# A change to a kernel

A Trainium2 kernel in raw Bass. Each change is traced through the code before it is run; then its result is given, and at the end why.

## The inputs

From the reference program:

~~~python
kernel_name = 'mk_gnn_preln_d1_gnn_r64_00b106'
_drawn_inputs = setup_inputs
def setup_inputs(seed: int=0):
    np.random.seed(seed)
    _w = jnp.asarray
    def _rec_inputs():
        import jax
        import jax.numpy as jnp
        _gk = jax.random.key(seed)
        x = -0.0003713 + 1 * jax.random.normal(jax.random.fold_in(_gk, 1), (100000, 128), jnp.float32)
        src = jax.random.randint(jax.random.fold_in(_gk, 2), (25000,), 0, 100000, jnp.int32)
        dst = jnp.minimum((100000 * jax.random.uniform(jax.random.fold_in(_gk, 3), (25000,)) ** 2.0).astype(jnp.int32), 99999)
        _o = jnp.argsort(dst, stable=True)
        src = src[_o]
        dst = dst[_o]
        return (x, src, dst)
    x, src, dst = _rec_inputs()
    def _L0_gnn_setup():
        import jax, jax.numpy as jnp
        import numpy as np
        N = 100000
        E = 15625
        D_IN = 128
        D_OUT = 128
        key = jax.random.key(seed)
        ks = jax.random.split(key, 6)
        ego_embedding = jax.random.normal(ks[0], (N, D_IN), dtype=jnp.float32)
        norm = jax.random.uniform(ks[1], (N, 1), dtype=jnp.float32)
        src = jax.random.randint(ks[2], (E,), 0, N, dtype=jnp.int32)
        dst = jax.random.randint(ks[3], (E,), 0, N, dtype=jnp.int32)
        s = 1.0 / np.sqrt(D_IN)
        W1 = jax.random.uniform(ks[4], (D_IN, D_OUT), dtype=jnp.float32, minval=-s, maxval=s)
        W2 = jax.random.uniform(ks[5], (D_IN, D_OUT), dtype=jnp.float32, minval=-s, maxval=s)
        return {'ego_embedding': ego_embedding, 'norm': norm, 'src': src, 'dst': dst, 'W1': W1, 'W2': W2}
    _L0_gnn_all = _L0_gnn_setup()
    _L0_gnn_in = {k: v for k, v in _L0_gnn_all.items() if k in ('W1', 'W2')}
    del _L0_gnn_all
    return {'x': x, 'src': src, 'dst': dst, 'L0_gnn_W1': _L0_gnn_in['W1'], 'L0_gnn_W2': _L0_gnn_in['W2']}
def setup_inputs(seed=0):
    import zlib
    import numpy as np
    out = dict(_drawn_inputs(seed))
    spreads = {}
    factors = {'L0_gnn_W2': 3.703}
    for name, (base, spread) in spreads.items():
        noise = np.random.default_rng([zlib.crc32(name.encode()), seed]).standard_normal(out[name].shape)
        drawn = base * np.exp(spread * noise) if base else spread * noise
        out[name] = jnp.asarray(drawn.astype(out[name].dtype))
    for name, factor in factors.items():
        out[name] = (out[name] * factor).astype(out[name].dtype)
    return out
~~~

## The kernel

This version passes the check below. Parts that the changes do not touch are left out, as marked.

~~~python
from contextlib import ExitStack
import numpy as np
import concourse.bass as bass
from concourse import mybir
ALU = mybir.AluOpType
ACT = mybir.ActivationFunctionType
AX = mybir.AxisListType
F32 = mybir.dt.float32
F16 = mybir.dt.float16
BF16 = mybir.dt.bfloat16
I32 = mybir.dt.int32
P = 128
D = 128
EPS = 1e-5
NORM_MIN = 1e-12
SLOPE = 0.2
TD = 16
TE = 4
TS = TD + 2 * TE
NQ = TD // 4
BUFS = 4
XBUFS = 6
DBUFS = 6
SBUFS = 3
UN = 12
class Step:
    def __init__(self, blk, r):
        self.blk, self.r = blk, r
    def __call__(self, d=0):
        return self.blk * UN + (self.r + d)
    def buf(self, d=0, n=BUFS):
        return (self.r + d) % n
    def dma(self, d=0, per=1, n=BUFS):
        return (self.blk * (UN // n) + ((self.r + d) // n + 1)) * (16 * per)
def gnn_preln_kernel(nc, x, src, dst, W1, W2, out):
    N = x.shape[0]
    E = src.shape[0]
    CH = P * TD
    STEPS = -(-N // CH)
    G = STEPS * TE
    assert G * P >= E and D == x.shape[1]
    LASTP = (N - (STEPS - 1) * CH) // TD
    assert (STEPS - 1) * CH + LASTP * TD == N
    Q = G // 2
    QW = 2 * P
    QF = E // QW
    QR = E - QF * QW
    assert QF == Q - 1 and 0 < QR < QW
    RW = G
    RL = E - (P - 1) * RW
    assert 0 < RL <= RW and 2 * RW + TE <= 512
    BEYOND = 1 << 17
    assert N < BEYOND
    PAD = float(1 << 20)
    AHEAD = 3
    LOOPS = (STEPS - 1 - AHEAD) // UN
    srcd = nc.dram_tensor("src_rows", [Q, QW], F32).ap()
    nfd = nc.dram_tensor("same_segment", [Q, QW], BF16).ap()
    GP = G * P
    CW = 4 * P
    padded = nc.dram_tensor("padded_edges", [2, GP], I32).ap()
    sdst = nc.dram_tensor("sorted_dst", [GP + 2, 1], I32).ap()
    ssrc = nc.dram_tensor("sorted_src", [GP + 2, 1], I32).ap()
    flagd = nc.dram_tensor("late_flag", [1, 1], I32).ap()
    lated = nc.dram_tensor("edge_rows", [Q * P, 2 * D], F32).ap()
    with ExitStack() as ctx:
        def sb(name, shape, dt=F32):
            return ctx.enter_context(nc.sbuf_tensor(name, shape, dt))
        def sem(name):
            return ctx.enter_context(nc.semaphore(name))
        def sems(name, n=BUFS):
            return [sem(f"{name}{i}") for i in range(n)]
# ... lines 73 to 83 left out
        xin = sb("xin", [P, DBUFS, TD * D])
        ybuf = sb("ybuf", [P, BUFS, TD * D])
        xo = sb("xo", [P, 2, TD * D])
        ct = sb("ct", [P, 2, 4 * D])
        xs = sb("xs", [P, XBUFS, TE, D])
        xd = sb("xd", [P, XBUFS, TE, D])
        srow = sb("srow", [P, BUFS, TE * P])
        ge = sb("ge", [P, 2, 2, TE * P], F16)
# ... lines 92 to 103 left out
        prod = sb("prod", [P, 2, TE * P])
        msg = sb("msg", [P, 2, TE * D])
        ye = sb("ye", [P, BUFS, TE * D])
        oe = sb("oe", [P, BUFS, TE, D])
        bst = sb("bst", [P, SBUFS, TS * 3])
        mean = bst[:, :, 1::3]
        m2 = bst[:, :, 2::3]
        guard = sb("guard", [P, DBUFS, TD + TE])
        sd = sb("sd", [P, 2 * TE])
        rs = sb("rs", [P, 2, 2 * TE])
        scs = sb("scs", [P, 2, 2 * TE])
        bia = sb("bia", [P, 2, 2 * TE])
        ss = sb("ss", [P, BUFS, TD + TE])
        d2 = sb("d2", [P, TD + 3 * TE])
        dd = sb("dd", [P, TD + 3 * TE])
        rd = sb("rd", [P, TD + 3 * TE])
        junk = sb("junk", [P, TD + TE, D], BF16)
        cjk = sb("cjk", [P, TE, RW], BF16)
        idx = sb("idx", [P, STEPS, 3, 2, 2], I32)
        idl = sb("idl", [P, Q, 2], I32)
        nd = sb("nd", [P, Q, 2])
        stage = sb("stage", [P, XBUFS, 2 * TE], I32)
        sstage = sb("sstage", [P, BUFS, TE], I32)
        lstage = sb("lstage", [P, 2, 2], I32)
        nf16 = sb("nf16", [Q, QW], BF16)
        rowi = sb("rowi", [Q, 2], I32)
        lim = sb("lim", [Q, 1])
        endc = sb("endc", [Q, 7])
        flr = sb("flr", [Q, 1])
        fli = sb("fli", [1, 1], I32)
        ucol = sb("ucol", [Q, 1])
        umax = sb("umax", [1, 1])
        ufli = sb("ufli", [1, 1], I32)
        lrow = sb("lrow", [P, 2, 2 * D])
        nat = xo[0:Q, 1, 0:5 * QW].bitcast(I32).rearrange("q (a w) -> q a w", a=5)
        natf = xo[0:Q, 0, :].rearrange("q (a w) -> q a w", a=8)
        df, nf, nl, cloc, fsm, flf, onesq, ioq = (ye[0:Q, k // 2, k % 2 * QW:(k % 2 + 1) * QW] for k in range(8))
        rows = ybuf[0:1, 0, 0:9 * P].rearrange("o (r p) -> o r p", r=9)
        iotai = oe[:, 0, :, :].rearrange("p t f -> p (t f)")[:, 0:QW].bitcast(I32)
        fdp = xo[:, 1, 5 * QW:5 * QW + 2 * RW].bitcast(I32).rearrange("p (a w) -> p a w", a=2)
        fdd = xo[:, 1, 5 * QW + 2 * RW:5 * QW + 3 * RW].bitcast(I32)
        masks = xin[:, 0, :].rearrange("p (k w) -> p k w", k=4)
        crow, crowf, cjunk, cio = (xin[:, 1, k * CW:(k + 1) * CW] for k in range(4))
        cioi = xin[:, 2, 0:CW].bitcast(I32)
        crowi = crow.bitcast(I32)
        place = xin[:, 2, CW:CW + 1].bitcast(I32)
        placek = xin[:, 2, CW + 1:CW + 5]
        tie = xin[:, 2, CW + 5:CW + 9]
        guardi = xin[0:1, 2, CW + 9:CW + 10].bitcast(I32)
        thr, dcf, cacc, rank = (xin[:, 2, 3 * P * 2 + k * G:3 * P * 2 + (k + 1) * G] for k in range(4))
        ecol = xin[:, 3, 0:3 * G].bitcast(I32).rearrange("p (g c) -> p g c", c=3)
        estage = xin[:, 3, 3 * G:3 * G + 6].bitcast(I32).rearrange("p (b c) -> p b c", b=2)
        pt = ctx.enter_context(nc.psum_tensor("pt", [P, 2, 512], F32))
        pu = ctx.enter_context(nc.psum_tensor("pu", [P, 2, 512], F32))
        pe_s = ctx.enter_context(nc.psum_tensor("pe_s", [P, 512], F32))
        pe_d = ctx.enter_context(nc.psum_tensor("pe_d", [P, 512], F32))
        pe_m = ctx.enter_context(nc.psum_tensor("pe_m", [P, 512], F32))
        pe_x = ctx.enter_context(nc.psum_tensor("pe_x", [P, 512], F32))
# ... lines 162 to 213 left out
        out_stored = sems("out_stored")
        late_stored = sems("late_stored")
        scattered = sems("scattered")
        staged = sem("staged")
        sstaged = sem("sstaged")
# ... lines 219 to 224 left out
        sd_ready = sem("sd_ready")
        rs_chain = sem("rs_chain")
        affine_ready = sem("affine_ready")
        relu_done = sem("relu_done")
        et_done = sem("et_done")
        sum_done = sem("sum_done")
        scan_done = sem("scan_done")
        prod_done = sem("prod_done")
        em_done = sem("em_done")
        msg_done = sem("msg_done")
        ye_done = sem("ye_done")
        t_done = sem("t_done")
        t_evac = sem("t_evac")
        m_done = sem("m_done")
        u_evac = sem("u_evac")
        y_done = sem("y_done")
        ss_done = sem("ss_done")
        d2_ready = sem("d2_ready")
        dd_ready = sem("dd_ready")
        rd_ready = sem("rd_ready")
        f_done = sem("f_done")
        late_got = sems("late_got", 2)
        late_put = sem("late_put")
        lstaged = sem("lstaged")
        def steps(eng, do, last):
            for i in range(UN):
                do(Step(0, i), i)
            with eng.Fori(1, LOOPS) as blk:
                for r in range(UN):
                    do(Step(blk, r), None)
            for i in range(LOOPS * UN, last + 1):
                do(Step(LOOPS, i - LOOPS * UN), i)
        def has(i, d):
            return i is None or 0 <= i + d < STEPS
        def whole(n):
            return [(0, n // 16 * 16), (n // 16 * 16, n)] if n % 16 else [(0, n)]
        def chunk(t, s, i, d):
            if i is not None and i + d == STEPS - 1:
                return t[(STEPS - 1) * CH:N, :].rearrange("(p t) f -> p (t f)", t=TD), whole(LASTP)
            return t[bass.ds(s(d) * CH, CH), :].rearrange("(p t) f -> p (t f)", t=TD), whole(P)
        def more(i, d):
            return 16 * (len(whole(LASTP)) - 1) if i is not None and i + d == STEPS - 1 else 0
        block = ctx.enter_context(nc.Block())
        @block.sync
        def _(sp):
            sp.dma_start(w1[:], W1).then_inc(s_w, 16)
            sp.dma_start(w2[:], W2).then_inc(s_w, 16)
            sp.wait_ge(s_filled, 1)
            flat = lambda t, a, b, q: t[a:b].rearrange("(q w) -> q w", q=q)
            for row, shift in ((0, 0), (2, 1), (3, None)):
                rows_of = flat(src, 0, QF * QW, QF) if shift is None else flat(dst, shift, QF * QW + shift, QF)
                for lo, hi in whole(QF):
                    sp.dma_start(nat[lo:hi, row, :], rows_of[lo:hi]).then_inc(s_nat, 16)
            sp.dma_start(nat[1:QF, 1, :], flat(dst, QW - 1, QF * QW - 1, QF - 1)).then_inc(s_nat, 16)
            sp.dma_start(nat[0:1, 1, 1:QW], flat(dst, 0, QW - 1, 1)).then_inc(s_nat, 16)
            sp.dma_start(nat[QF:Q, 0, 0:QR], flat(dst, QF * QW, E, 1)).then_inc(s_nat, 16)
            sp.dma_start(nat[QF:Q, 1, 0:QR + 1], flat(dst, QF * QW - 1, E, 1)).then_inc(s_nat, 16)
            sp.dma_start(nat[QF:Q, 2, 0:QR - 1], flat(dst, QF * QW + 1, E, 1)).then_inc(s_nat, 16)
            sp.dma_start(nat[QF:Q, 3, 0:QR], flat(src, QF * QW, E, 1)).then_inc(s_nat, 16)
            for a, at in ((0, 0), (1, 1)):
                for lo, hi in ((0, 112), (112, P - 1)):
                    sp.dma_start(fdp[at + lo:at + hi, a, :], flat(dst, lo * RW, hi * RW, hi - lo)).then_inc(s_fd, 16)
            sp.dma_start(fdp[P - 1:P, 0, 0:RL], flat(dst, (P - 1) * RW, E, 1)).then_inc(s_fd, 16)
            sp.wait_ge(s_endc, 1)
            sp.dma_start(nfd, nf16[:]).then_inc(s_nfd, 16)
            sp.dma_start(srcd, natf[:, 0, :]).then_inc(s_nfd, 16)
            sp.wait_ge(s_nfd, 32)
            same_flat = nfd.rearrange("q w -> (q w)")
            src_flat = srcd.rearrange("q w -> (q w)")
            def load_srow(s, d):
                sp.dma_start(
                    srow[:, s.buf(d), :],
                    src_flat[bass.ds(s(d) * (TE * P), TE * P)].rearrange("(o w) -> o w", o=1).to_broadcast([P, TE * P]),
                ).then_inc(srow_loaded[s.buf(d)], 16)
            for i in range(3):
                load_srow(Step(0, 0), i)
            sp.wait_ge(s_late, 1)
            sp.dma_start(flagd, fli[:]).then_inc(s_flag, 16)
            def load_x(s, i, d):
                src_rows, parts = chunk(x, s, i, d)
                b = s.buf(d, DBUFS)
                for half, loaded in enumerate((x_loaded, x_loaded2)):
                    f = slice(half * TD * D // 2, (half + 1) * TD * D // 2)
                    for lo, hi in parts:
                        sp.dma_start(xin[lo:hi, b, f], src_rows[lo:hi, f]).then_inc(loaded[b], 16)
            for d in range(2):
                load_x(Step(0, 0), 0, d)
            def do(s, i):
                if has(i, -4):
                    sp.wait_ge(f_done, s(-3))
                if has(i, 2):
                    load_x(s, i, 2)
                if has(i, 0):
                    sp.dma_start(
                        same[:, s.buf(), :],
                        same_flat[bass.ds(s() * (TE * P), TE * P)].rearrange("(o w) -> o w", o=1).to_broadcast([P, TE * P]),
                    ).then_inc(same_loaded[s.buf()], 16)
                if has(i, 3):
                    if has(i, -1):
                        sp.wait_ge(ge_done, s())
                    load_srow(s, 3)
                if has(i, -4):
                    dst_rows, parts = chunk(out, s, i, -4)
                    for lo, hi in parts:
                        sp.dma_start(dst_rows[lo:hi], xo[lo:hi, s.buf(-4, 2), :]).then_inc(out_stored[s.buf(-4)], 16)
                    sp.dma_start(lated[bass.ds(s(-4) * (2 * P), 2 * P), :].rearrange("(h p) w -> p h w", h=2),
                                 oe[:, s.buf(-4), :, :].rearrange("p (h t) f -> p h (t f)", h=2)
                                 ).then_inc(late_stored[s.buf(-4)], 16)
            steps(sp, do, STEPS + 3)
            for b in range(BUFS):
                n = len(range(b, STEPS, BUFS))
                sp.wait_ge(out_stored[b], 16 * n + (more(STEPS - 1, 0) if b == (STEPS - 1) % BUFS else 0))
                sp.wait_ge(late_stored[b], 16 * n)
        @block.gpsimd
        def _(pool):
            pool.memset(ident[:], 0.0).then_inc(s_zero, 1)
            pool.iota(iotai, pattern=[[1, QW]], base=0, channel_multiplier=0)
            pool.iota(rowi[:, 0:1], pattern=[[0, 1]], base=0, channel_multiplier=1).then_inc(s_iota, 1)
            pool.wait_ge(s_zero, 1)
            pool.affine_select(out=ident[:], in_=ident[:], compare_op=ALU.not_equal, fill=1.0, base=0,
                               pattern=[[-1, P]], channel_multiplier=1).then_inc(s_ident, 1)
            pool.wait_ge(s_uflag, 1)
            unsorted = pool.value_load(ufli[:], min_val=0, max_val=1)
            with pool.If(unsorted > 0):
# ... lines 349 to 364 left out
                def load_chunk(c):
                    pool.dma_start(crowi, padded[0, bass.ds(c * CW, CW)].rearrange("(o w) -> o w", o=1)
                                   .to_broadcast([P, CW])).then_inc(u_row, 16)
                load_chunk(0)
                with pool.Fori(1, GP // CW) as c:
# ... lines 370 to 373 left out
                def stage_group(g, b):
                    pool.tensor_copy(estage[:, b, :], ecol[:, bass.ds(g, 1), :].rearrange("p o c -> p (o c)")
                                     ).then_inc(u_staged, 1)
                def put_group(g, b, first=False, last=False):
                    if not first:
                        pool.wait_ge(u_put, g * 32)
                    pool.wait_ge(u_staged, g + 1)
                    if not last:
                        stage_group(g + 1, 1 - b)
                    for c, to in ((1, sdst), (2, ssrc)):
                        pool.indirect_dma_start(
                            out=to, out_offset=bass.IndirectOffsetOnAxis(ap=estage[:, b, 0:1], axis=0),
                            in_=estage[:, b, c:c + 1], in_offset=None, bounds_check=end_limit, oob_is_err=False,
                        ).then_inc(u_put, 16)
# ... lines 388 to 403 left out
            row_limit = pool.to_reg(N - 1)
            def gather(to, rows, index, limit, done):
                pool.indirect_dma_start(out=to, out_offset=None, in_=rows,
                                        in_offset=bass.IndirectOffsetOnAxis(ap=index, axis=0),
                                        bounds_check=limit, oob_is_err=False).then_inc(done, 16)
            def scatter(rows, index, done):
                pool.indirect_dma_start(out=out, out_offset=bass.IndirectOffsetOnAxis(ap=index, axis=0),
                                        in_=rows, in_offset=None,
                                        bounds_check=row_limit, oob_is_err=False).then_inc(done, 16)
            def stage_gather(s, d):
                pool.tensor_copy(stage[:, s.buf(d, XBUFS), :],
                                 idx[:, bass.ds(s(d), 1), 0:2, :, :].rearrange("p o a q h -> p (o a q h)")
                                 ).then_inc(staged, 1)
            def stage_scatter(s, d):
                pool.tensor_copy(sstage[:, s.buf(d), :],
                                 idx[:, bass.ds(s(d), 1), 2:3, :, :].rearrange("p o a q h -> p (o a q h)")
                                 ).then_inc(sstaged, 1)
            def gather_rows(s, i, d):
                b = s.buf(d, XBUFS)
                if has(i, d - XBUFS):
                    pool.wait_ge(relu_done, s(d - XBUFS + 1))
                    pool.wait_ge(f_done, s(d - XBUFS + 1))
                after = d - XBUFS + 1
                if has(i, after):
                    used = s.buf(after, XBUFS)
                    pool.wait_ge(xs_got[used], s.dma(after, TE, XBUFS))
                    pool.wait_ge(xd_got[used], s.dma(after, TE, XBUFS))
                pool.wait_ge(staged, s(d + 1))
                if has(i, d + 1):
                    stage_gather(s, d + 1)
                for k in range(TE):
                    gather(xs[:, b, k, :], x, stage[:, b, k:k + 1], row_limit, xs_got[b])
                for k in range(TE):
                    gather(xd[:, b, k, :], x, stage[:, b, TE + k:TE + k + 1], row_limit, xd_got[b])
            stage_gather(Step(0, 0), 0)
            stage_scatter(Step(0, 0), 0)
            for i in range(AHEAD):
                gather_rows(Step(0, i), i, 0)
            def do(s, i):
                if has(i, AHEAD):
                    gather_rows(s, i, AHEAD)
                if has(i, -3):
                    b = s.buf(-3)
                    pool.wait_ge(f_done, s(-2))
                    pool.wait_ge(out_stored[b], s.dma(-3) + more(i, -3))
                    if has(i, -4):
                        pool.wait_ge(out_stored[s.buf(-4)], s.dma(-4))
                    if has(i, -6):
                        pool.wait_ge(scattered[s.buf(-6)], s.dma(-6, TE))
                    pool.wait_ge(sstaged, s(-2))
                    if has(i, -2):
                        stage_scatter(s, -2)
                    for k in range(TE):
                        scatter(oe[:, b, k, :], sstage[:, b, k:k + 1], scattered[b])
            steps(pool, do, STEPS + 2)
            for b in range(BUFS):
                n = len(range(b, STEPS, BUFS))
                pool.wait_ge(scattered[b], 16 * TE * n)
                pool.wait_ge(out_stored[b], 16 * n + (more(STEPS - 1, 0) if b == (STEPS - 1) % BUFS else 0))
                pool.wait_ge(late_stored[b], 16 * n)
            pool.wait_ge(s_flag, 16)
            late = pool.value_load(flagd, min_val=0, max_val=1)
            with pool.If(late > 0):
                def bring(q, b):
                    pool.tensor_copy(lstage[:, b, :], idl[:, bass.ds(q, 1), :].rearrange("p o h -> p (o h)")
                                     ).then_inc(lstaged, 1)
                    pool.dma_start(lrow[:, b, :], lated[bass.ds(q * P, P), :]).then_inc(late_got[b], 16)
                def put(q, b, times, first=False, last=False):
                    pool.wait_ge(late_got[b], times * 16 + 16)
                    if not first:
                        pool.wait_ge(late_put, q * 32)
                    pool.wait_ge(lstaged, q + 1)
                    if not last:
                        bring(q + 1, 1 - b)
                    for h in range(2):
                        scatter(lrow[:, b, h * D:(h + 1) * D], lstage[:, b, h:h + 1], late_put)
# ... lines 480 to 488 left out
        def _(dve):
            link = [0]
            def chain(ins):
                link[0] += 1
                ins.then_inc(s_ch, 1)
                dve.wait_ge(s_ch, link[0])
# ... lines 495 to 516 left out
            with nc.allow_low_precision(reason="sums of one -1 and three zeros"):
                dve.tensor_reduce(pickq[:], pick[:].rearrange("p (q a) -> p q a", a=4), AX.X, ALU.add).then_inc(s_const, 1)
            dve.wait_ge(s_nat, 16 * (6 + 3 * len(whole(QF))))
            dve.scalar_tensor_tensor(flf, nat[:, 1, :], 0.0, nat[:, 0, :], ALU.add, ALU.is_gt, accum_out=ucol[:]
# ... lines 521 to 549 left out
            with dve.If(unsorted > 0):
                ulink = [0]
                def uchain(ins, after=0):
                    ulink[0] += 1
                    ins.then_inc(u_ch, 1)
                    dve.wait_ge(u_ch, ulink[0] + after)
# ... lines 556 to 569 left out
                with dve.Fori(0, GP // CW) as c:
# ... lines 571 to 579 left out
                    for k in range(4):
                        dve.wait_ge(u_ch, c * each + (before + 1 + G + k))
                        dve.scalar_tensor_tensor(cjunk, crowf, dcf[:, bass.ds(c * 4 + k, 1)], masks[:, k, :],
                                                 ALU.is_equal, ALU.mult, accum_out=tie[:, k:k + 1]).then_inc(u_ch, 1)
                    dve.wait_ge(u_ch, c * each + (before + 1 + G + 4))
                    dve.tensor_tensor(rank, rank, cacc, ALU.add).then_inc(u_ch, 1)
                    dve.wait_ge(u_ch, c * each + (before + 2 + G + 4))
                    dve.tensor_tensor(rank[:, bass.ds(c * 4, 4)], rank[:, bass.ds(c * 4, 4)], tie, ALU.add
                                      ).then_inc(u_ch, 1)
                dve.wait_ge(u_ch, GP // CW * each + before)
                dve.tensor_scalar(ecol[:, :, 0], rank, 1.0, None, ALU.add).then_inc(u_rank, 1)
                dve.wait_ge(u_rank, 1)
                dve.wait_ge(u_back, 96)
# ... lines 593 to 603 left out
            chain(dve.tensor_reduce(rows[0:1, 5, 0:1], pe_s[0:1, 3 * P:3 * P + Q], AX.X, ALU.max))
            dve.tensor_copy(fli[:], rows[0:1, 5, 0:1]).then_inc(s_late, 1)
            chain(dve.tensor_tensor_scan(rows[0:1, 3, 0:Q], rows[0:1, 1, 0:Q], rows[0:1, 0, 0:Q], 0.0,
                                         ALU.mult, ALU.add))
            dve.tensor_tensor(rows[0:1, 4, 1:Q], rows[0:1, 2, 1:Q], rows[0:1, 3, 0:Q - 1], ALU.mult).then_inc(s_carryrow, 1)
            dve.wait_ge(s_carry, 1)
            chain(dve.tensor_copy(flr[:], pe_d[0:Q, 0:1]))
# ... lines 611 to 621 left out
            dve.tensor_tensor_scan(rows[0:1, 8, Q - 1::-1], rows[0:1, 7, Q - 1::-1], rows[0:1, 6, Q - 1::-1], 0.0,
                                   ALU.mult, ALU.add).then_inc(s_totalrow, 1)
            dve.wait_ge(s_totals, 1)
            chain(dve.tensor_copy(flr[:], pe_d[0:Q, 0:1]))
# ... lines 626 to 643 left out
            dve.tensor_scalar(ftab[:, 0, :], fdp[:, 0, :], 32.0, None, ALU.mult)
            dve.tensor_scalar(ftab[:, 1, :], fdp[:, 1, :], 0.25, None, ALU.mult).then_inc(s_ftab, 1)
            ndf = nd[:].rearrange("p q h -> p (q h)")
            s4f = s4[:].rearrange("p q h -> p (q h)")
            def row_masks(s, d, i=None):
                h = s.buf(d, 2)
                dve.wait_ge(srow_loaded[s.buf(d)], s.dma(d))
                if i is None or i + d >= 2:
                    dve.wait_ge(lk_done, s(d - 1) * 2)
                dve.tensor_scalar(ge[:, h, 0, :], srow[:, s.buf(d), :], first[:, 0:1], None, ALU.is_ge)
                dve.tensor_scalar(ge[:, h, 1, :], srow[:, s.buf(d), :], first[:, 0:1], None, ALU.is_equal
                                  ).then_inc(ge_done, 1)
            def count_pair(s, d, half):
                dve.wait_ge(lk_done, s(d) * 2 + (half + 1))
                for k in range(2):
                    last = dve.tensor_scalar(cjk[:, half * 2 + k, :], pe_x[:, k * RW:(k + 1) * RW],
                                             s4f[:, bass.ds(s(d) * TE + (half * 2 + k), 1)], None,
                                             ALU.is_equal, ALU.add, accum_out=cnt[:, half * 2 + k:half * 2 + k + 1])
                last.then_inc(cnt_done, 1)
            def degrees(s, d):
                dve.wait_ge(cnt_done, s(d) * 2 + 2)
                dve.scalar_tensor_tensor(deg[:], cnt[:], 1.0, pe_x[:, 2 * RW:2 * RW + TE], ALU.max, ALU.add
                                         ).then_inc(dg_chain, 1)
                dve.wait_ge(dg_chain, s(d + 1))
                dve.tensor_tensor(d2[:, TD + TE:TD + 2 * TE], deg[:], ndf[:, bass.ds(s(d) * TE, TE)], ALU.mult
                                  ).then_inc(dg_done, 1)
            for d in range(2):
                row_masks(Step(0, 0), d, 0)
            for half in range(2):
                count_pair(Step(0, 0), 0, half)
            degrees(Step(0, 0), 0)
            row_masks(Step(0, 0), 2, 0)
            for half in range(2):
                count_pair(Step(0, 0), 1, half)
            dve.wait_ge(dd_ready, 1)
            dve.reciprocal(rd[:], dd[:]).then_inc(rd_ready, 1)
            degrees(Step(0, 0), 1)
            def row_pair(s, d, at, rows):
                return dve.bn_stats(bst[:, s.buf(d, SBUFS), at * 3:(at + 2) * 3], rows)
            def dense_pair(s, d, t, i=None):
                b = s.buf(d, DBUFS)
                if t == 0:
                    dve.wait_ge(x_loaded[b], s.dma(d, 1, DBUFS) + more(i, d))
                if t == TD // 2:
                    dve.wait_ge(x_loaded2[b], s.dma(d, 1, DBUFS) + more(i, d))
                last = row_pair(s, d, t, xin[:, b, t * D:(t + 2) * D].rearrange("p (r f) -> p f r", r=2))
                if t == TD - 2:
                    last.then_inc(bn_done, 1)
            def edge_pair(s, d, k):
                e, t = s.buf(d, XBUFS), k % 2 * 2
                if k == 0:
                    dve.wait_ge(xs_got[e], s.dma(d, TE, XBUFS))
                if k == 2:
                    dve.wait_ge(xd_got[e], s.dma(d, TE, XBUFS))
                rows = xs if k < 2 else xd
                last = row_pair(s, d, TD + k * 2, rows[:, e, t:t + 2, :].rearrange("p r f -> p f r"))
                if k == 3:
                    last.then_inc(be_done, 1)
            def stats_guard(s, d):
                dve.wait_ge(bn_done, s(d + 1))
                dve.tensor_scalar(guard[:, s.buf(d, DBUFS), 0:TD], m2[:, s.buf(d, SBUFS), 0:TD], NORM_MIN * NORM_MIN / D,
                                  EPS * NORM_MIN * NORM_MIN, ALU.mult, ALU.add)
            def mean_part(s, d, k):
                h = s.buf(d, 2)
                m = mean[:, s.buf(d, SBUFS), 0:TD].rearrange("p (q a) -> p a q", a=4)
                r = rest[:].rearrange("p (q a) -> p a q", a=4)
                wide = parts[:, h, :].rearrange("p (a b) -> p a b", b=3 * TD + 1)
                part = [wide[:, :, j * TD:(j + 1) * TD:4] for j in range(3)]
                dve.wait_ge(bn_done, s(d + 1))
                if k:
                    dve.wait_ge(part_chain, s(d) * 3 + k)
                if k == 0:
                    dve.tensor_copy(part[0], m).then_inc(part_chain, 1)
                elif k == 1:
                    dve.tensor_tensor(r, m, part[0], ALU.subtract).then_inc(part_chain, 1)
                elif k == 2:
                    dve.tensor_copy(part[1], r).then_inc(part_chain, 1)
                else:
                    dve.tensor_tensor(part[2], r, part[1], ALU.subtract).then_inc(parts_done, 1)
            def out_row(s, t):
                b, e = s.buf(-2), s.buf(-2, XBUFS)
                if t < TE:
                    f = slice(t * D, (t + 1) * D)
                    dve.scalar_tensor_tensor(oe[:, b, t, :], ye[:, b, f], rd[:, TD + t:TD + t + 1], xd[:, e, t, :],
                                             ALU.mult, ALU.add)
                else:
                    f = slice((t - TE) * D, (t - TE + 1) * D)
                    last = dve.scalar_tensor_tensor(xo[:, s.buf(-2, 2), f], ybuf[:, b, f], rd[:, t - TE:t - TE + 1],
                                                    xin[:, s.buf(-2, DBUFS), f], ALU.mult, ALU.add)
                    if t == TD + TE - 1:
                        last.then_inc(f_done, 1)
            for k in range(4):
                edge_pair(Step(0, 0), 0, k)
            for d in range(2):
                for t in range(0, TD, 2):
                    dense_pair(Step(0, 0), d, t, 0)
                for k in range(4):
                    mean_part(Step(0, 0), d, k)
                stats_guard(Step(0, 0), d)
            def do(s, i):
                if has(i, -1):
                    b, h, hp = s.buf(-1), s.buf(-1, 2), s.buf(-2, 2)
                    dve.wait_ge(et_done, s())
                    dve.wait_ge(same_loaded[b], s.dma(-1))
                    if has(i, -3):
                        dve.wait_ge(em_done, s(-2))
                    if i == 1:
                        start = 0.0
                    else:
                        dve.wait_ge(scan_done, s(-1))
                        start = agg[:, hp, TE * P - 1:TE * P]
                    dve.tensor_tensor_scan(agg[:, h, :], same[:, b, :], pe_s[:], start, ALU.mult, ALU.add
                                           ).then_inc(scan_done, 1)
                if has(i, 0):
                    e, h = s.buf(0, XBUFS), s.buf(0, 2)
                    dve.wait_ge(sd_ready, s(1))
                    if has(i, -2):
                        dve.wait_ge(relu_done, s(-1))
                    dve.reciprocal(rs[:, h, :], sd[:]).then_inc(rs_chain, 1)
                if has(i, -1):
                    hh = s.buf(-1, 2)
                    dve.wait_ge(scan_done, s())
                    dve.tensor_tensor(hsum[:, hh, :], pe_d[:], agg[:, hh, :], ALU.add).then_inc(sum_done, 1)
                    dve.tensor_tensor(prod[:, hh, :], pe_d[:], agg[:, hh, :], ALU.mult).then_inc(prod_done, 1)
                if has(i, 0):
                    dve.wait_ge(rs_chain, s() * 2 + 1)
                    dve.wait_ge(rd_ready, s(1))
                    dve.tensor_tensor(scs[:, h, :], rs[:, h, :], rd[:, TD + TE:TD + 3 * TE], ALU.mult).then_inc(rs_chain, 1)
                    dve.wait_ge(rs_chain, s() * 2 + 2)
                    dve.scalar_tensor_tensor(bia[:, h, :], mean[:, s.buf(0, SBUFS), TD:TS], -1.0, scs[:, h, :], ALU.mult, ALU.mult
                                             ).then_inc(affine_ready, 1)
                if has(i, 2):
                    dve.wait_ge(mt_done, s(1))
                if has(i, -1):
                    dve.wait_ge(u_evac, s() * NQ)
                for q in range(NQ):
                    if has(i, -1):
                        yb = ybuf[:, s.buf(-1), q * 512:(q + 1) * 512]
                        last = dve.scalar_tensor_tensor(yb, yb, SLOPE, yb, ALU.mult, ALU.max)
                        if q == NQ - 1:
                            last.then_inc(y_done, 1)
                    if has(i, 1):
                        edge_pair(s, 1, q)
                if has(i, 2):
                    count_pair(s, 2, 0)
                if has(i, -2):
                    dve.wait_ge(ss_done, s(-1))
                    dve.tensor_tensor(d2[:, 0:TD + TE], ss[:, s.buf(-2), :], guard[:, s.buf(-2, DBUFS), :], ALU.max
                                      ).then_inc(d2_ready, 1)
                if has(i, 3):
                    row_masks(s, 3)
                dve.wait_ge(dd_ready, s(2))
                dve.reciprocal(rd[:], dd[:]).then_inc(rd_ready, 1)
                if has(i, -2):
                    dve.wait_ge(rd_ready, s(2))
                    if has(i, -6):
                        dve.wait_ge(scattered[s.buf(-2)], s.dma(-6, TE))
                        dve.wait_ge(late_stored[s.buf(-2)], s.dma(-6))
                    if has(i, -4):
                        dve.wait_ge(out_stored[s.buf(-4)], s.dma(-4))
                for k in range(TD // 2):
                    if has(i, -2):
                        for t in range(k * 5 // 2, (k + 1) * 5 // 2):
                            out_row(s, t)
                    if has(i, 2):
                        dense_pair(s, 2, 2 * k, i)
                if has(i, 2):
                    mean_part(s, 2, 0)
                    count_pair(s, 2, 1)
                    mean_part(s, 2, 1)
                    stats_guard(s, 2)
                    mean_part(s, 2, 2)
                    degrees(s, 2)
                    mean_part(s, 2, 3)
                if has(i, -1):
                    mb = msg[:, s.buf(-1, 2), :]
                    dve.wait_ge(msg_done, s())
                    dve.tensor_tensor(ye[:, s.buf(-1), :], pe_m[:], mb, ALU.max).then_inc(ye_done, 1)
            steps(dve, do, STEPS + 1)
        @block.scalar
        def _(act):
            act.wait_ge(dg_done, 1)
            act.activation(dd[:], d2[:], ACT.Sqrt).then_inc(dd_ready, 1)
            def means(s, d, i):
                act.wait_ge(mt_done, s(d + 1))
                if has(i, d - 2):
                    act.wait_ge(t_done, s(d - 1) * NQ)
                act.copy(mt[:, s.buf(d, 2), :], pe_s[0:3 * TD, :]).then_inc(mt_ready, 1)
            means(Step(0, 0), 0, 0)
            def do(s, i):
                def relu_quarter(q):
                    act.wait_ge(t_done, s() * NQ + (q + 1))
                    if q >= 2 or has(i, -1):
                        act.wait_ge(m_done, s() * NQ + (q - 1))
                    act.activation(ct[:, q % 2, :], pt[:, q % 2, :], ACT.Relu).then_inc(t_evac, 1)
                def copy_quarter(q):
                    act.wait_ge(m_done, s() * NQ + (q + 1))
                    act.copy(ybuf[:, s.buf(), q * 512:(q + 1) * 512], pu[:, q % 2, :]).then_inc(u_evac, 1)
                def relu_rows(to, rows, scale, bias):
                    for t in range(TE):
                        last = act.activation(to[:, t, :], rows[:, t, :], ACT.Relu, bias=bias[:, t:t + 1],
                                              scale=scale[:, t:t + 1])
                    return last
                def squares(d, first, last):
                    b = s.buf(d)
                    for t in range(first, last):
                        act.activation(junk[:, t, :], ybuf[:, b, t * D:(t + 1) * D], ACT.Square,
                                       accum_out=ss[:, b, t:t + 1])
                if has(i, 0):
# ... lines 853 to 865 left out
                if has(i, 0):
                    if has(i, -4):
                        act.wait_ge(f_done, s(-3))
                    copy_quarter(0)
                if has(i, -2):
                    b = s.buf(-2)
                    act.wait_ge(ye_done, s(-1))
                    for t in range(TE):
                        last = act.activation(junk[:, TD + t, :], ye[:, b, t * D:(t + 1) * D], ACT.Square,
# ... lines 875 to 880 left out
                if has(i, 1):
                    act.wait_ge(dg_done, s(2))
                act.wait_ge(rd_ready, s(1))
                act.activation(dd[:], d2[:], ACT.Sqrt).then_inc(dd_ready, 1)
                if has(i, 0):
                    e, h = s.buf(0, XBUFS), s.buf(0, 2)
# ... lines 887 to 892 left out
                if has(i, 0):
                    relu_rows(hd[:, h], xd[:, e], scs[:, h, TE:2 * TE], bia[:, h, TE:2 * TE]).then_inc(relu_done, 1)
                if has(i, -1):
                    act.wait_ge(em_done, s())
                    if has(i, -3):
                        act.wait_ge(ye_done, s(-2))
                    act.activation(msg[:, s.buf(-1, 2), :], pe_m[:], ACT.Copy, scale=SLOPE).then_inc(msg_done, 1)
                if has(i, 1):
# ... lines 901 to 914 left out
        def _(pe):
# ... lines 916 to 926 left out
            pe.wait_ge(s_carryrow, 1)
            pe.matmul(pe_d[0:Q, 0:1], rows[0:1, 4, 0:Q], ones[0:1, 0:1], start=True, stop=True).then_inc(s_carry, 1)
            pe.wait_ge(s_firstc, 1)
            for k in range(2):
                last = pe.matmul(pe_s[0:1, k * P:k * P + Q], endc[:, 5 + k:6 + k], ident[0:Q, 0:Q], start=True, stop=True)
            last.then_inc(s_firsts, 1)
            pe.wait_ge(s_totalrow, 1)
            pe.matmul(pe_d[0:Q, 0:1], rows[0:1, 8, 1:Q + 1], ones[0:1, 0:1], start=True, stop=True).then_inc(s_totals, 1)
            pe.wait_ge(s_natf, 1)
            for h in range(2):
# ... lines 937 to 962 left out
            def means(s, d, i):
                pe.wait_ge(parts_done, s(d + 1))
                for a in range(4):
                    last = pe.matmul(pe_s[0:3 * TD, a * P:(a + 1) * P], parts[:, s.buf(d, 2), a * 3 * TD:(a + 1) * 3 * TD],
                                     identb[:], start=True, stop=True)
                last.then_inc(mt_done, 1)
            means(Step(0, 0), 0, 0)
            def do(s, i):
                def turn_quarter(q):
                    if q >= 2 or has(i, -1):
                        pe.wait_ge(t_evac, s() * NQ + (q - 1))
                    pe.wait_ge(mt_ready, s(1))
                    for t in range(4):
                        col = q * 4 + t
                        pe.matmul(pt[:, q % 2, t * D:(t + 1) * D], xin[:, s.buf(0, DBUFS), col * D:(col + 1) * D], ident[:],
                                  is_transpose=True, start=t == 0, stop=False)
                    pe.matmul(pt[:, q % 2, :], pickq[:, q:q + 1].to_broadcast([3 * TD, D]), mt[:, s.buf(0, 2), :],
                              start=False, stop=True).then_inc(t_done, 1)
                def mul_quarter(q):
                    pe.wait_ge(t_evac, s() * NQ + (q + 1))
                    if q >= 2 or has(i, -1):
                        pe.wait_ge(u_evac, s() * NQ + (q - 1))
                    for t in range(4):
                        f = slice(t * D, (t + 1) * D)
                        last = pe.matmul(pu[:, q % 2, f], ct[:, q % 2, f], w1[:], start=True, stop=True)
                    last.then_inc(m_done, 1)
# ... lines 989 to 998 left out
                if has(i, -1):
# ... lines 1000 to 1002 left out
                    if has(i, -2):
                        pe.wait_ge(ye_done, s(-1))
                    for t in range(TE):
                        f = slice(t * D, (t + 1) * D)
# ... lines 1007 to 1034 left out
def kernel(**inputs):
# ... lines 1036 to 1039 left out
    for name in ("x", "src", "dst", "L0_gnn_W1", "L0_gnn_W2"):
        a = np.ascontiguousarray(inputs[name])
        arrays[f"in_{name}"] = a
        args.append(nc.dram_tensor(f"in_{name}", a.shape, mybir.dt.from_np(a.dtype), kind="ExternalInput").ap())
    out = nc.dram_tensor("out", arrays["in_x"].shape, F32, kind="ExternalOutput").ap()
# ... lines 1045 to 1048 left out
~~~

## The check

Each version is built for the chip and then run in the instruction-level simulator with its race detector on. The run must end, and the outputs must be finite and agree with the reference within bounds. A version can fail by a data race, a semaphore race, a deadlock, NaN or inf, wrong values, a read of memory that it has not written, or a refusal by the build. The simulator fills memory that was never written with NaN and refuses most reads of bytes that still belong to an earlier tile.

## Change 1, to the kernel above

~~~diff
--- before.py
+++ after.py
@@ -116,7 +116,7 @@
         ss = sb("ss", [P, BUFS, TD + TE])
         d2 = sb("d2", [P, TD + 3 * TE])
         dd = sb("dd", [P, TD + 3 * TE])
-        rd = sb("rd", [P, TD + 3 * TE])
+        rd = sb("rd", [P, 2, TD + 3 * TE])
         junk = sb("junk", [P, TD + TE, D], BF16)
         cjk = sb("cjk", [P, TE, RW], BF16)
         idx = sb("idx", [P, STEPS, 3, 2, 2], I32)
@@ -243,6 +243,8 @@
         dd_ready = sem("dd_ready")
         rd_ready = sem("rd_ready")
         f_done = sem("f_done")
+        oe_scaled = sem("oe_scaled")
+        oe_done = sem("oe_done")
         late_got = sems("late_got", 2)
         late_put = sem("late_put")
         lstaged = sem("lstaged")
@@ -327,6 +329,7 @@
                     dst_rows, parts = chunk(out, s, i, -4)
                     for lo, hi in parts:
                         sp.dma_start(dst_rows[lo:hi], xo[lo:hi, s.buf(-4, 2), :]).then_inc(out_stored[s.buf(-4)], 16)
+                    sp.wait_ge(oe_done, s(-3))
                     sp.dma_start(lated[bass.ds(s(-4) * (2 * P), 2 * P), :].rearrange("(h p) w -> p h w", h=2),
                                  oe[:, s.buf(-4), :, :].rearrange("p (h t) f -> p h (t f)", h=2)
                                  ).then_inc(late_stored[s.buf(-4)], 16)
@@ -422,7 +425,6 @@
                 b = s.buf(d, XBUFS)
                 if has(i, d - XBUFS):
                     pool.wait_ge(relu_done, s(d - XBUFS + 1))
-                    pool.wait_ge(f_done, s(d - XBUFS + 1))
                 after = d - XBUFS + 1
                 if has(i, after):
                     used = s.buf(after, XBUFS)
@@ -443,14 +445,24 @@
                 if has(i, AHEAD):
                     gather_rows(s, i, AHEAD)
                 if has(i, -3):
-                    b = s.buf(-3)
-                    pool.wait_ge(f_done, s(-2))
+                    b, e, h = s.buf(-3), s.buf(-3, XBUFS), s.buf(-1, 2)
+                    pool.wait_ge(ye_done, s(-2))
+                    pool.wait_ge(rd_ready, s(1))
+                    if has(i, -7):
+                        pool.wait_ge(scattered[b], s.dma(-7, TE))
+                        pool.wait_ge(late_stored[b], s.dma(-7))
+                    rows = ye[:, b, :].rearrange("p (t f) -> p t f", t=TE)
+                    pool.tensor_tensor(oe[:, b, :, :], rows, rd[:, h, TD:TD + TE].unsqueeze(2).to_broadcast([P, TE, D]),
+                                       ALU.mult).then_inc(oe_scaled, 1)
+                    pool.wait_ge(oe_scaled, s(-2))
+                    pool.tensor_tensor(oe[:, b, :, :], oe[:, b, :, :], xd[:, e, :, :], ALU.add).then_inc(oe_done, 1)
                     pool.wait_ge(out_stored[b], s.dma(-3) + more(i, -3))
                     if has(i, -4):
                         pool.wait_ge(out_stored[s.buf(-4)], s.dma(-4))
                     if has(i, -6):
                         pool.wait_ge(scattered[s.buf(-6)], s.dma(-6, TE))
                     pool.wait_ge(sstaged, s(-2))
+                    pool.wait_ge(oe_done, s(-2))
                     if has(i, -2):
                         stage_scatter(s, -2)
                     for k in range(TE):
@@ -676,7 +688,7 @@
             for half in range(2):
                 count_pair(Step(0, 0), 1, half)
             dve.wait_ge(dd_ready, 1)
-            dve.reciprocal(rd[:], dd[:]).then_inc(rd_ready, 1)
+            dve.reciprocal(rd[:, 1, :], dd[:]).then_inc(rd_ready, 1)
             degrees(Step(0, 0), 1)
             def row_pair(s, d, at, rows):
                 return dve.bn_stats(bst[:, s.buf(d, SBUFS), at * 3:(at + 2) * 3], rows)
@@ -721,17 +733,12 @@
                 else:
                     dve.tensor_tensor(part[2], r, part[1], ALU.subtract).then_inc(parts_done, 1)
             def out_row(s, t):
-                b, e = s.buf(-2), s.buf(-2, XBUFS)
-                if t < TE:
-                    f = slice(t * D, (t + 1) * D)
-                    dve.scalar_tensor_tensor(oe[:, b, t, :], ye[:, b, f], rd[:, TD + t:TD + t + 1], xd[:, e, t, :],
-                                             ALU.mult, ALU.add)
-                else:
-                    f = slice((t - TE) * D, (t - TE + 1) * D)
-                    last = dve.scalar_tensor_tensor(xo[:, s.buf(-2, 2), f], ybuf[:, b, f], rd[:, t - TE:t - TE + 1],
-                                                    xin[:, s.buf(-2, DBUFS), f], ALU.mult, ALU.add)
-                    if t == TD + TE - 1:
-                        last.then_inc(f_done, 1)
+                b = s.buf(-2)
+                f = slice(t * D, (t + 1) * D)
+                last = dve.scalar_tensor_tensor(xo[:, s.buf(-2, 2), f], ybuf[:, b, f], rd[:, s.buf(0, 2), t:t + 1],
+                                                xin[:, s.buf(-2, DBUFS), f], ALU.mult, ALU.add)
+                if t == TD - 1:
+                    last.then_inc(f_done, 1)
             for k in range(4):
                 edge_pair(Step(0, 0), 0, k)
             for d in range(2):
@@ -768,7 +775,7 @@
                 if has(i, 0):
                     dve.wait_ge(rs_chain, s() * 2 + 1)
                     dve.wait_ge(rd_ready, s(1))
-                    dve.tensor_tensor(scs[:, h, :], rs[:, h, :], rd[:, TD + TE:TD + 3 * TE], ALU.mult).then_inc(rs_chain, 1)
+                    dve.tensor_tensor(scs[:, h, :], rs[:, h, :], rd[:, s.buf(-1, 2), TD + TE:TD + 3 * TE], ALU.mult).then_inc(rs_chain, 1)
                     dve.wait_ge(rs_chain, s() * 2 + 2)
                     dve.scalar_tensor_tensor(bia[:, h, :], mean[:, s.buf(0, SBUFS), TD:TS], -1.0, scs[:, h, :], ALU.mult, ALU.mult
                                              ).then_inc(affine_ready, 1)
@@ -793,17 +800,16 @@
                 if has(i, 3):
                     row_masks(s, 3)
                 dve.wait_ge(dd_ready, s(2))
-                dve.reciprocal(rd[:], dd[:]).then_inc(rd_ready, 1)
+                if has(i, -4):
+                    dve.wait_ge(oe_done, s(-3))
+                dve.reciprocal(rd[:, s.buf(0, 2), :], dd[:]).then_inc(rd_ready, 1)
                 if has(i, -2):
                     dve.wait_ge(rd_ready, s(2))
-                    if has(i, -6):
-                        dve.wait_ge(scattered[s.buf(-2)], s.dma(-6, TE))
-                        dve.wait_ge(late_stored[s.buf(-2)], s.dma(-6))
                     if has(i, -4):
                         dve.wait_ge(out_stored[s.buf(-4)], s.dma(-4))
                 for k in range(TD // 2):
                     if has(i, -2):
-                        for t in range(k * 5 // 2, (k + 1) * 5 // 2):
+                        for t in range(2 * k, 2 * k + 2):
                             out_row(s, t)
                     if has(i, 2):
                         dense_pair(s, 2, 2 * k, i)
@@ -818,6 +824,8 @@
                 if has(i, -1):
                     mb = msg[:, s.buf(-1, 2), :]
                     dve.wait_ge(msg_done, s())
+                    if has(i, -5):
+                        dve.wait_ge(oe_done, s(-4))
                     dve.tensor_tensor(ye[:, s.buf(-1), :], pe_m[:], mb, ALU.max).then_inc(ye_done, 1)
             steps(dve, do, STEPS + 1)
         @block.scalar
~~~

### Trace

1. Hunks in diff order.
- `rd` grows to two slots: [P, 2, 28] F32.
- `oe_scaled` and `oe_done` are new semaphores.
- SP: `sp.wait_ge(oe_done, s(-3))` goes before the `lated` store that reads `oe`.
- Pool `gather_rows`: the wait `f_done >= s(d - XBUFS + 1)` is removed; `xs` and `xd` slots are affected.
- Pool `do`: `f_done` wait out; waits on `ye_done`, `rd_ready`, `scattered`, `late_stored` in; two `tensor_tensor` write `oe` from `ye`, `rd`, `xd`; an `oe_done` wait before the scatters.
- DVE prologue: `reciprocal` into `rd[:, 1, :]`.
- DVE `out_row`: the four edge rows leave; `rd` is read at slot `s.buf(0, 2)`.
- DVE `scs`: reads `rd` at `s.buf(-1, 2)`.
- DVE step: `oe_done >= s(-3)` before the reciprocal; `scattered` and `late_stored` waits removed; loop bounds of `out_row` changed.
- DVE `ye` write: `oe_done >= s(-4)` added.

2. Sizes. N=100000 and CH=2048 give STEPS=49, LASTP=106. G=196. UN=12, so 2, 3, 4 and 6 slots all divide it. `rd` grows by 112 bytes per partition; the total cannot be formed from the printed lines. Two more semaphores are added.

3. `rd` slots. The prologue writes slot 1 and raises `rd_ready` to 1. DVE step i writes slot i%2 and raises it to i+2. `scs` at step 0 reads `buf(-1, 2)`=1, the prologue's slot, after `rd_ready >= 1`; at step 5 it reads slot 0, written at step 4, after `rd_ready >= 6`. `out_row` at step i reads slot i%2 after `rd_ready >= i+2`. These agree.

4. Pool's read of `rd`. Pool step 3 handles tile 0: h = `buf(-1, 2)` = 0, `rd_ready >= 4`, which DVE step 2 reaches. That reciprocal is the one tile 0 used before, so the value is right. Slot 0 is rewritten at DVE step 4, which waits `oe_done >= 1`, raised by Pool's tile 0 add. At DVE step 20 the wait is 17, tile 16, whose reader used the slot from step 18. This closes.

5. `ye`. Tile j is written at DVE step j+1, raising `ye_done` to j+1. Pool at step 3 waits `ye_done >= 1`. DVE step 5 writes tile 4 into slot 0, over tile 0, after `oe_done >= 1`. Closed by `dve.wait_ge(oe_done, s(-4))`.

6. `oe`. Pool step 7 writes tile 4 in slot 0, over tile 0. It waits `scattered[0] >= s.dma(-7, TE)` = 64 and `late_stored[0] >= 16`. Tile 0's four scatters give 64 and its store 16. SP's store of tile 0 at step 4 waits `oe_done >= 1`. The add reads the multiply's result after `oe_scaled >= s(-2)` = 1. Operands are F32 in SBUF, with no PSUM, as GpSimd requires. The scatters wait `oe_done` as well. Good here.

7. Does an `oe_done` wait close a cycle? DVE step 8 needs `oe_done >= 5`, tile 4 at Pool step 7. That step needs `ye_done >= 5` (DVE step 5), `rd_ready >= 8` (DVE step 6) and earlier Pool steps. Pool step 6 waits for `out_stored` of tile 3, which SP issues at step 7 after `f_done >= 4` (DVE step 5) and before its own `oe_done >= 4`. Pool raises `oe_done` to 4 before its `out_stored` wait. All of these lie behind DVE step 8, so no cycle appears.

8. `xd`, the read that moved engines. The moved reader is `pool.tensor_tensor(oe[:, b, :, :], oe[:, b, :, :], xd[:, e, :, :], ALU.add)` with e = `s.buf(-3, XBUFS)`. In the same `do`, the earlier line is `gather_rows(s, i, AHEAD)`, which writes `xd[:, s.buf(3, XBUFS), k, :]`. With XBUFS=6, i+3 and i-3 are equal modulo 6. Question: is tile i-3 still unread when the gather of tile i+3 is issued?

9. By hand at Pool step 3. `gather_rows(s, 3, 3)` fetches tile 6 into slot (3+3)%6 = 0. Its waits are `relu_done >= s(-2)` = 1, then `xs_got[1]` and `xd_got[1]` for tile 1 at 64, and `staged >= 7`. The removed line asked `f_done >= 1`, which formerly certified that DVE had finished its `xd` read for tile 0. `relu_done >= 1` says that ACT finished tile 0's activations, but nothing of Pool's add. The four gathers into `xd[:, 0, k, :]` are then issued. Only afterwards, in the same step, does Pool add from `xd[:, 0, :, :]` for tile 0.

10. Can anything order the transfer against that add? Between them stand `ye_done >= 1`, `rd_ready >= 4` and `oe_scaled >= 1`. None of them depends on `xd_got[0]` reaching 128, the full count of tile 6. DVE waits that count in `edge_pair` for tile 6, at DVE step 5, which is later than `rd_ready` 4. The Trainium skill's DMA page says the ordering an author has is the completion semaphore after its full increment; issue on the Pool queue does not complete the transfer. So the DMA write of slot 0 and the add's read of slot 0 overlap with no order.

11. Middle and last trips. At step 20 the gather writes tile 23 into slot 5, and the add reads tile 17 in slot 5: the same. The last gather is tile 48 at step 45, slot 0, against tile 42 in slot 0. From step 46 on there is no gather, so only tiles 43 to 48 escape. On every earlier step the desired row is either overwritten or being overwritten, so values would also be wrong if the transfer lands first.

12. Remaining removals. For `xs`, the readers are ACT's activations (`relu_done`) and DVE statistics, whose results `relu_done` depends on. The Pool `f_done` wait before scatters is covered by `out_stored`, since SP stores after `f_done`. The DVE waits on `scattered` and `late_stored` moved to Pool with the `oe` write. `out_row` now runs t=0..15 over k=0..7 and raises `f_done` at 15. Lines 853 to 865 and 887 to 892 are left out (partly left out: kernel); the finding does not need them.

13. Weighing. The slots of `rd`, `ye` and `oe` are ordered, and no deadlock or illegal operand shows. The `xd` slot is refilled by a gather issued before the add that still needs the old rows, with no wait on either side. This exists on every schedule from Pool step 3 and is the first fault met; wrong values would be its consequence. The forecast is a data race.

Verdict before the run: it fails with a data race (chance of passing: 3 in 100).

### Result

The version failed with a data race.

~~~text
RaceCondition: Single-core race (core 0)
READ(xd) without proper synchronization with prior op WRITE(xd) that updates xd_got0 to 80, but this READ only waited on xd_got0 >= 64. The prior op is SDMA packets on SWDGE queue 0 (qPoolDynamic) engines 0,1,2,3,4,5,6,7,8,9,10,11,12,13,14,15 (#52 on engine 0).
Prior Instruction I-962 :  PL DMACopy out=[dt.float32@xd_set:[[3072, 128], [1, 128]]] in=[dt.float32@in_x_set:[[128, 100000], [1, 128]], dt.int32@stage_set+4:[[48, 128], [1, 1]], R[Pool_val_99999_887]] queue=qPoolDynamic mode=Copy oob_is_err=False cce_op=AluOpType.bypass single_packet=False ant_dge_precooked=False  update:S[xd_got0]+=16
Current Instruction I-970 :  PL TensorTensor wait:S[oe_scaled]>=1 out=[dt.float32@oe_set:[[2048, 128], [1, 512]]] in=[dt.float32@oe_set:[[2048, 128], [1, 512]], dt.float32@xd_set:[[3072, 128], [1, 512]]] op=AluOpType.add  update:S[oe_done]++1
~~~

## Trying a fix

Steps 8 to 10 found it: I-962 is a tile 6 gather into `xd` slot 0, raising `xd_got0` past 64 to 80, and I-970 is tile 0's add. The gather must follow that add and wait for `oe_done`; a wait without reordering would deadlock Pool.

~~~diff
--- before.py
+++ after.py
@@ -426,4 +426,5 @@
                 if has(i, d - XBUFS):
                     pool.wait_ge(relu_done, s(d - XBUFS + 1))
+                    pool.wait_ge(oe_done, s(d - XBUFS + 1))
                 after = d - XBUFS + 1
                 if has(i, after):
@@ -443,6 +444,4 @@
                 gather_rows(Step(0, i), i, 0)
             def do(s, i):
-                if has(i, AHEAD):
-                    gather_rows(s, i, AHEAD)
                 if has(i, -3):
                     b, e, h = s.buf(-3), s.buf(-3, XBUFS), s.buf(-1, 2)
@@ -457,4 +456,7 @@
                     pool.wait_ge(oe_scaled, s(-2))
                     pool.tensor_tensor(oe[:, b, :, :], oe[:, b, :, :], xd[:, e, :, :], ALU.add).then_inc(oe_done, 1)
+                if has(i, AHEAD):
+                    gather_rows(s, i, AHEAD)
+                if has(i, -3):
                     pool.wait_ge(out_stored[b], s.dma(-3) + more(i, -3))
                     if has(i, -4):
~~~

At Pool step i the add raises `oe_done` to i-2, which the gather of tile i+3 then awaits, so the slot is free. The add needs `rd_ready` i+1 from DVE step i-1, which uses edge rows only up to tile i, gathered at Pool step i-3; no cycle appears. No memory is added. The remaining risk is another fault, hidden by the first, in the moved waits or in left-out lines. Chance of passing: 86 in 100.

The patched version passed the check.

The passing run confirms the cure: each `xd` refill now follows Pool's add and waits for its `oe_done`. It also bears out the forecast that no cycle forms. It was one run, so neither the moved call nor the new wait is proven alone, and the patched version was not run on a chip. What it gives up is issuing a gather before that step's two `tensor_tensor` calls and their waits. The `xs` gathers are held too, though the add does not read `xs`.

## Why change 1 failed

The message names a write and a read of `xd` that nothing orders. The rule is that a refill may be issued only once the last compute read of the old rows is known to be finished. The Trainium skill's DMA page adds that only a full completion count shows that data has landed. A wait for that count before the add would order the pair, but the add would then read tile 6's rows.

Before the change, `pool.wait_ge(f_done, s(d - XBUFS + 1))` held the refill until DVE had read them. A chip would be harmed: the add could take tile 6's rows, wholly or partly.

The trace in hindsight. The forecast before the first run was right. Steps 8 to 10 decided it: equal slots modulo 6, gather first, and nothing that orders the add's read before the refill.

Step 11's "On every earlier step the desired row is either overwritten or being overwritten" says too much. Pool steps 0 to 2 make no add, and from step 3 on the add may also read the old rows before the transfer touches them, since nothing orders the two.

Step 7 followed the deadlock question at one tile. The failing run stopped too early to test it; only the patched version, with its moved gather, ended. Step 12's `xs` claim rests partly on left-out ACT lines. The patched version keeps the `rd`, `ye` and `oe` waits of steps 4 to 6, and it passed.

To carry over. When the last compute read of a rotating slot moves to another engine, the refill must be ordered after the completion of that read in its new place. Where one queue issues both, compute both slot numbers for one step: the read of a slot must stand before its refill.
